# A change to a kernel

A Trainium2 kernel in raw Bass. Each change is traced through the code before it is run; then its result is given, and at the end why.

## The inputs

From the reference program:

~~~python
kernel_name = 'mk_decoder_postln_d1_seqx_r2_d645f7'
~~~

The reference program's inputs, by name, type and shape:

~~~text
x: float32 [32, 100, 512]
ctx_1024: float32 [32, 722, 512]
L0_attn_Wq: float32 [512, 512]
L0_attn_Wk: float32 [512, 512]
L0_attn_Wv: float32 [512, 512]
L0_attn_Wo: float32 [512, 512]
L0_attn_bo: float32 [512]
L0_attn_w: float32 [16]
L0_attn_v: float32 [16]
L0_xattn_Wq: float32 [512, 512]
L0_xattn_bq: float32 [512]
L0_xattn_Wk: float32 [512, 512]
L0_xattn_bk: float32 [512]
L0_xattn_Wv: float32 [512, 512]
L0_xattn_bv: float32 [512]
L0_xattn_Wo: float32 [512, 512]
L0_xattn_bo: float32 [512]
L0_ffn_w_gate: int32 [1536, 512]
L0_ffn_w_up: int32 [1536, 512]
L0_ffn_w_down: int32 [512, 1536]
~~~

## The kernel

This version passes the check below. Parts that the changes do not touch are left out, as marked.

~~~python
from contextlib import ExitStack
import math
import concourse.bass as bass
from concourse import mybir
B, T, S, D, H = 32, 100, 722, 512, 16
HD = D // H
F = 1536
P = 128
KD = D // P
KF = F // P
N = B * T
GT = 640
NG = N // GT
TT = GT // P
HALF = GT // 2
HALF_P = P // 2
QUADS = H // 4
QT = 4 * T
# ... lines 19 to 31 left out
def wait(eng, sem, value):
    if isinstance(value, int) and value <= 0:
        return
    eng.wait_ge(sem, value)
def wait_apart(eng, sem, value, passed):
    wait(eng, sem, value)
    eng.sem_inc(passed, 1)
# ... lines 39 to 59 left out
    def load(sp, which=every):
# ... lines 61 to 77 left out
def phase_self_attention(nc, sem, passed, xT, wq, wk, wv, w, v, v_d, o_d, x, bo, bq, x1_d, cq_d, raws, cross_w,
# ... lines 79 to 81 left out
    UNITS = 2 * HALVES + TT
    TOTAL = NG * UNITS
# ... lines 84 to 93 left out
    LAST_UNITS = 28
    with ExitStack() as ctx, ExitStack() as of_attention, ExitStack() as of_units, ExitStack() as of_outputs:
        def sb(name, shape, dt=F32):
            return of_attention.enter_context(nc.sbuf_tensor("A_" + name, shape, dt))
        def right(held, name, shape, dt=F32):
            return held.enter_context(nc.sbuf_tensor(name, shape, dt, side="right"))
        def unit_sb(name, shape, dt=F32):
            return right(of_units, "A_" + name, shape, dt)
        def out_sb(name, shape, dt=F32):
            return right(of_outputs, "C_" + name, shape, dt)
# ... lines 104 to 106 left out
        ident = cross_w("ident", [P, P], F32)
        minus_half = cross_w("minus_half", [P, 1], F32)
        largest = cross_w("biggest1", [P, 1], F32), cross_w("biggest_all", [P, 1], F32), cross_w("inexact", [P, 1], I32)
        W = [Split(unit_sb, n, [P, KD, D]) for n in ("wq", "wk", "wv")]
        wv_raw = unit_sb("wv_raw", [P, KD, D])
        xraw = unit_sb("xraw", [P, KD, GT])
        xs = [Split(unit_sb, f"x{i}", [P, KD, GT]) for i in range(2)]
# ... lines 114 to 117 left out
        rhat = sb("rhat", [T, H, T])
# ... lines 119 to 128 left out
        ps_t, ps_o = psum("ps_t"), psum("ps_o")
        ps_a = [psum(f"ps_a{i}") for i in range(2)]
        ps_u = [*ps_a, ps_t]
        first_loaded = [sem("A_first_loaded0"), sem("A_first_loaded1")]
        x_loaded, x_high, x_low = sem("A_x_loaded"), sem("A_x_high"), sem("A_x_low")
        first_high, first_low = sem("A_first_high"), sem("A_first_low")
        wq_loaded = [sem(f"A_wq_loaded{m}") for m in range(KD)]
        w_loaded = [None, *[sem(f"A_w_loaded{n}") for n in (1, 2)]]
        w_high, w_low, rows_loaded = sem("A_w_high"), sem("A_w_low"), sem("A_rows_loaded")
        next_loaded, consts = sem("A_next_loaded"), sem("A_consts")
        arg_done, arg_exp, rhat_step, rhat_done = (sem("A_" + n) for n in ("arg_done", "arg_exp", "rhat_step", "rhat_done"))
        unit_done, unit_out = sem("A_unit_done"), sem("A_unit_out")
        v_stored = [sem(f"A_v_stored{i}") for i in range(V_RING)]
        v_loaded = [sem(f"A_v_loaded{i}") for i in range(3)]
        s_done, rel_done, max_done = (sem("A_" + n) for n in ("s_done", "rel_done", "max_done"))
        exp_done, inv_done, norm_done = (sem("A_" + n) for n in ("exp_done", "inv_done", "norm_done"))
# ... lines 145 to 151 stand in the diff
            r -= 0 if h == 0 else HALVES + 2
            return r // KD, r % KD, h
        def units_before(s):
            return min(TOTAL, BEFORE + -(-TOTAL * s // B))
        def slot(s, i):
            first, last = units_before(s), units_before(s + 1)
            return range(min(first + i, last), min(first + i + 1, last) if i < 3 else last)
        def in_ring(t):
            return t // HALF % RING * HALF + t % HALF
        def scored_before(n):
            return -(-(n - RING + 1) * HALF // T)
        def beyond(n):
            first = n * HALF // T * T
            return first + T - n * HALF if n % RING == 0 and 0 < first < n * HALF else 0
        def last_unit(b):
            g, r = divmod(b * T + T - 1, GT)
            return UNITS * g + (HALVES - 1 if r < HALF else 2 * HALVES + 1)
        assert units_before(LAST_UNITS) < units_before(LAST_UNITS + 1) == TOTAL
        for s in range(B):
            g, r = divmod(s * T + T - 1, GT)
            assert units_before(s) > last_unit(s)
            assert units_before(s + 1) > UNITS * g + V_UNIT[r // P]
        assert all(beyond(n) <= EXTRA for n in range(2 * NG))
        bo_b, bq_c = out_sb("bo_b", [P, D]), out_sb("bq_c", [P, KD])
        oraw, os = out_sb("oraw", [P, KD, GT]), Split(out_sb, "o", [P, KD, GT])
        xb = out_sb("xb", [P, TT, D])
        r = [out_sb(f"r{i}", [P, D]) for i in range(2)]
        stats = [out_sb(f"stats{i}", [P, 6]) for i in range(2)]
# ... lines 180 to 187 stand in the diff
        x1s = Split(out_sb, "x1s", [P, KD, GT])
        ints = [out_sb(f"ints{j}", [P, F], I32) for j in range(3)]
        cross = [Split(cross_w, n, [P, KD, D]) for n in ("cross_wk", "cross_wv")]
        ctx_at = nc.sbuf_base
        ctx0 = Split(lambda n, shape, dt: nc.alloc_sbuf_tensor_at(n, shape, dt, offset=ctx_at + (n[-3:] == "low") * 4 * KD * S),
                     "D_ctx0", [P, KD, S])
        ctx0_raw = [staging[k // 2][:, :, :].rearrange("p k n -> p (k n)")[:, k % 2 * S:(k % 2 + 1) * S] for k in range(KD)]
        ctx0_loaded, ctx0_high, ctx0_low = sem("C_ctx0_loaded"), sem("C_ctx0_high"), sem("C_ctx0_low")
        ps_y, ps_tx = ps_a, [ps_s[:, 0, :], ps_s[:, 1, :]]
        ps_q = [ps_s[:, 2, :], ps_s[:, 3, :], ps_t[:, :], ps_o[:, :]]
        b_loaded = sem("C_b_loaded")
        w_loaded_c = [sem("C_w_loaded0"), sem("C_w_loaded1")]
        w_high_c, w_low_c = sem("C_w_high"), sem("C_w_low")
        o_loaded = sem("C_o_loaded")
        o_high, o_low = sem("C_o_high"), sem("C_o_low")
        xb_loaded, xb_done = sem("C_x_loaded"), sem("C_xb_done")
        y_done, r_done, stat_done, mv_done, eps_done = (sem("C_" + n) for n in
                                                        ("y_done", "r_done", "stat_done", "mv_done", "eps_done"))
        rstd_done, x1_done, x1_stored = sem("C_rstd_done"), sem("C_x1_done"), sem("C_x1_stored")
# ... lines 207 to 211 left out
        assert KD <= NG - 1
        with nc.Block() as block:
            c_load, c_high, c_low = split_weights([r.rearrange("(k p) n -> p k n", p=P) for r in raws], norm_w + cross,
                                                  [t[:, :, :] for t in staging], w_loaded_c, w_high_c, w_low_c, present=2)
            @block.sync
            def _(sp):
                x_cols = xT.rearrange("(k p) t -> p k t", p=P)
                o_tiled = o_d.rearrange("(m p) t -> p m t", p=P)
                def load_x(g):
# ... lines 221 to 223 left out
                    sp.dma_start(xraw[:, :, :], x_cols[:, :, col(g * GT, GT)]).then_inc(x_loaded, 16)
# ... lines 225 to 230 left out
                def load_v(b):
                    n = (b * T + T - 1) // P
                    wait(sp, pv_done, b - 2)
                    sp.wait_ge(v_stored[n % V_RING], 16 * (n // V_RING + 1))
                    sp.dma_start(vs[b % 3][:, :], v_d[col(b * T, T), :]).then_inc(v_loaded[b % 3], 16)
                def move(b):
                    sp.wait_ge(turn_done, 2 * (b + 1))
                    wait(sp, pv_done, b - 1)
# ... lines 239 to 248 left out
                def load_o(g):
                    wait(sp, o_low, TT * g)
                    sp.dma_start(oraw[:, :, :], o_d.rearrange("(k p) t -> p k t", p=P)[:, :, col(g * GT, GT)])\
                      .then_inc(o_loaded, 16)
                def load_x1(g):
                    wait(sp, r_done, TT * g)
                    sp.dma_start(xb[:, :, :], x[col(g * GT, GT), :].rearrange("(i p) n -> p i n", p=P))\
                      .then_inc(xb_loaded, 16)
                def store(g):
                    sp.wait_ge(x1_done, TT * (g + 1))
                    sp.dma_start(x1_d[col(g * GT, GT), :].rearrange("(i p) n -> p i n", p=P), x1[:, :, :])\
                      .then_inc(x1_stored, 16)
                def store_q(g):
                    for m in range(KD):
                        sp.wait_ge(qf_done, QU * g + 2 * (m + 1))
                        sp.dma_start(cq_d.rearrange("(m p) t -> p m t", p=P)[:, m, col(g * GT, GT)],
                                     qo[:, m, :]).then_inc(q_stored, 16)
# ... lines 266 to 284 left out
                    sp.dma_start(dst[:, :], row.rearrange("(a h) -> a h", a=1).broadcast_to([T, H])).then_inc(rows_loaded, 16)
                sp.dma_start(wv_raw[:, :, :], wv.rearrange("(k p) n -> p k n", p=P)).then_inc(w_loaded[2], 16)
                load_x(1)
                sp.wait_ge(w_low, KD)
                for m in range(4):
                    sp.dma_start(staging[0][HD * m:HD * (m + 1), :, :],
                                 next_w[0][col(m * P, P), :].rearrange("(j d) n -> d j n", j=4)).then_inc(next_loaded, 16)
                def first_outputs(i):
                    sp.dma_start(oraw[:, :, i * P:(i + 1) * P],
                                 o_d.rearrange("(k p) t -> p k t", p=P)[:, :, i * P:(i + 1) * P]).then_inc(o_loaded, 16)
                def first_x(i):
                    sp.dma_start(xb[:, i, :], x[i * P:(i + 1) * P, :]).then_inc(xb_loaded, 16)
                stored = 0
                for s in range(B + 3):
# ... lines 299 to 304 stand in the diff
                        load_x((s + 4) // 6 + 1)
                    if s >= 4:
# ... lines 307 to 334 stand in the diff
                for i in range(2):
                    sp.wait_ge(o_stored[i], 16 * (B // 2))
                sp.sem_inc(b_freed, 1)
                load_o(2)
                c_load(sp, [2, 3])
                load_ints(0)
                for g in range(NG - 1):
                    if g + 2 < NG:
                        load_x1(g + 2)
                    store(g + 1)
                    if g + 3 < NG:
                        load_o(g + 3)
                    store_q(g)
                    if g + 1 < KD:
                        load_ints(g + 1)
                    if g == 2:
                        sp.wait_ge(w_low_c, 4 * KD)
# ... lines 352 to 354 left out
                sp.wait_ge(x1_stored, 16 * NG)
                store_q(NG - 1)
            @block.gpsimd
            def _(pool):
                pool.iota(dist_i[:, :], [[-1, T]], base=0, channel_multiplier=1).then_inc(consts, 1)
                pool.memset(ident[:, :], 0.0).then_inc(consts, 1)
                pool.wait_ge(consts, 2)
                pool.affine_select(out=ident[:, :], in_=ident[:, :], compare_op=ALU.not_equal, fill=1.0,
                                   base=0, pattern=[[-1, P]], channel_multiplier=1).then_inc(consts, 1)
                def split_x(g, k):
                    if k == 0:
                        wait(pool, unit_done, UNITS * (g - 1))
# ... lines 367 to 372 left out
                    pool.wait_ge(inv_done, 2 * b + half + 1)
                    part = e[b % 2][0:T, HH * half:HH * (half + 1), 0:T]
                    pool.tensor_tensor(part, part, inv[:, half, :].unsqueeze(2).broadcast_to([T, HH, T]), ALU.mult)\
                        .then_inc(norm_done, 1)
                def copy_diagonal(b, splits):
                    pool.wait_ge(turn_done, 2 * (b + 1))
                    wait(pool, pv_done, b - 1)
                    pool.wait_ge(norm_done, 2 * (b + 1))
                    pool.wait_ge(x_low, splits)
                    for a in range(BLOCKS):
                        rows = slice(32 * a, 32 * (a + 1))
                        pool.tensor_copy(pT[b % 2][rows, a, :, :], turned[rows, a, :, :]).then_inc(diag_done, 1)
                    pool.wait_ge(diag_done, BLOCKS * (b + 1))
                def add_bias(g, i):
# ... lines 387 to 392 stand in the diff
                pool.memset(pT[1][:, :, :, :], 0.0).then_inc(cleared, 1)
                second = slice(HALF, GT)
                pool.wait_ge(first_loaded[1], 16)
                pool.wait_ge(w_low, KD)
                pool.tensor_copy(xs[0][0][:, :, second], xraw[:, :, second]).then_inc(x_high, 1)
                pool.wait_ge(x_high, 1)
                pool.tensor_tensor(xs[0][1][:, :, second], xraw[:, :, second], xs[0][0][:, :, second].bitcast(F32),
                                   ALU.subtract).then_inc(x_low, 1)
                for k in range(KD - 1):
                    split_x(1, k)
                pool.wait_ge(rhat_step, 2 * QUADS + 1)
                pool.affine_select(out=rhat[:, :, :], in_=rhat[:, :, :], compare_op=ALU.is_ge, fill=-MASK,
                                   base=0, pattern=[[0, H], [-1, T]], channel_multiplier=1).then_inc(rhat_done, 1)
                split_x(1, KD - 1)
                pool.memset(pT[0], 0.0).then_inc(cleared, 1)
# ... lines 408 to 432 stand in the diff
                    pool.wait_ge(ctx0_high, k + 1)
                    pool.tensor_tensor(ctx0[1][:, k, :], ctx0_raw[k], ctx0[0][:, k, :].bitcast(F32), ALU.subtract)\
                        .then_inc(ctx0_low, 1)
                pool.wait_ge(ctx0_low, KD)
            @block.scalar
            def _(act):
                def high_w(n, k):
                    if n == 0:
                        act.wait_ge(wq_loaded[k], 16)
                        tile = slice(k * P, (k + 1) * P)
                        act.activation(W[0][0][:, :, tile], staging[0][:, :, tile], ACT.Copy).then_inc(w_high, 1)
                        return
                    raw = (staging[1], wv_raw)[n - 1]
                    act.wait_ge(w_loaded[n], 16)
                    act.activation(W[n][0][:, k, :], raw[:, k, :], ACT.Copy).then_inc(w_high, 1)
                def table_exp(m):
# ... lines 449 to 452 left out
                    heads = rhat[:, 4 * m:4 * m + 4, :]
                    act.activation(heads, heads, ACT.Exp).then_inc(arg_exp, 1)
                def take_unit(u):
                    g, r = divmod(u, UNITS)
                    act.wait_ge(unit_done, u + 1)
# ... lines 458 to 478 left out
                def take_result(b):
                    act.wait_ge(pv_done, b + 1)
# ... lines 481 to 483 left out
                def high_o(g, i):
                    cols = slice(i * P, (i + 1) * P)
                    act.wait_ge(o_loaded, 16 * (g + TT))
                    wait(act, y_done, TT * (g - 1) + i + 1)
                    act.activation(os[0][:, :, cols], oraw[:, :, cols], ACT.Copy).then_inc(o_high, 1)
# ... lines 489 to 498 left out
                    high_w(0, k)
                for k in range(KD):
                    high_w(1, k)
                for u in range(units_before(0)):
                    take_unit(u)
                    if u < KD:
                        high_w(2, u)
                    if 1 <= u <= QUADS:
                        table_exp(u - 1)
                for s in range(B + 3):
                    b, c = s - 3, s - 1
                    for i in range(4):
                        if 0 <= c < B and i < 2:
                            exps(c, i)
                        for u in slot(s, i):
# ... lines 514 to 531 stand in the diff
                        high_x1(g, i)
                    if g + 2 < NG:
                        for i in range(TT):
                            high_o(g + 2, i)
                    if g == 0:
                        act.wait_ge(b_freed, 1)
                        act.wait_ge(pv_done, B)
                        c_high(act, [2, 3])
                act.wait_ge(ctx0_loaded, 16 * KD)
                for k in range(KD):
                    act.activation(ctx0[0][:, k, :], ctx0_raw[k], ACT.Copy).then_inc(ctx0_high, 1)
                act.wait_ge(ctx0_high, KD)
            @block.vector
            def _(dve):
                def low_w(n):
# ... lines 547 to 558 left out
                def table_arguments(m):
# ... lines 560 to 565 left out
                    for i in range(4):
                        h = 4 * i + m
                        dve.tensor_scalar(rhat[:, 4 * m + i, :], dist[:, :], wb[:, h:h + 1], vb[:, h:h + 1],
                                          ALU.mult, ALU.add).then_inc(arg_done, 1)
                def table_rest(m):
                    heads, done = rhat[:, 4 * m:4 * m + 4, :], 2 * m
# ... lines 572 to 578 left out
                    for i in range(4):
                        h = 4 * i + m
                        last = dve.tensor_scalar(rhat[:, 4 * m + i, :], rhat[:, 4 * m + i, :], ev[:, h:h + 1], None, ALU.mult)
                    last.then_inc(rhat_step, 1)
                def scale(b):
                    dve.wait_ge(s_done, b + 1)
                    wait(dve, turn_done, 2 * (b - 1))
                    dve.scalar_tensor_tensor(
                        e[b % 2][0:T, :, 0:T].rearrange("p (a m) t -> p a m t", a=4),
                        ps_s[0:T, :, 0:QT].rearrange("p a (m t) -> p a m t", t=T), FLOOR,
                        rhat[:, :, :].rearrange("p (a m) t -> p a m t", a=4), ALU.max, ALU.mult).then_inc(rel_done, 1)
# ... lines 590 to 596 left out
                    dve.wait_ge(exp_done, H * b + HH * (half + 1))
                    wait(dve, norm_done, 2 * (b - 1) + half + 1)
                    dve.reciprocal(inv[:, half, :], rowsum[:, half, :]).then_inc(inv_done, 1)
                def turn_blocks(b, half):
                    dve.wait_ge(norm_done, 2 * b + half + 1)
                    wait(dve, moved, 16 * MOVES * b)
                    wait(dve, diag_done, BLOCKS * b)
                    dve.transpose(turned[:, :, HH * half:HH * (half + 1), :].rearrange("p j h r -> p h j r"),
                                  e[b % 2][:, HH * half:HH * (half + 1), :].rearrange("p h (j r) -> p h j r", r=32))\
                       .then_inc(turn_done, 1)
                def low_o(g, i):
                    cols = slice(i * P, (i + 1) * P)
                    dve.wait_ge(o_high, TT * g + i + 1)
                    dve.wait_ge(o_loaded, 16 * (g + TT))
                    dve.tensor_tensor(os[1][:, :, cols], oraw[:, :, cols], os[0][:, :, cols].bitcast(F32),
# ... lines 612 to 619 stand in the diff
                                      ALU.subtract, ALU.mult).then_inc(x1_done, 1)
                def norm_tile(g, i):
                    n = TT * g + i
                    s = n % 2
                    dve.wait_ge(y_done, n + 1)
                    dve.wait_ge(xb_done, n + 1)
                    wait(dve, x1_done, n - 1)
                    dve.tensor_tensor(r[s][:, :], ps_y[s][:, :], xb[:, i, :], ALU.add).then_inc(r_done, 1)
                    dve.wait_ge(r_done, n + 1)
                    dve.bn_stats(stats[s][:, :], r[s][:, :]).then_inc(stat_done, 1)
                    wait_apart(dve, stat_done, n + 1, passed)
                    dve.bn_aggr(mv[s][:, :], stats[s][:, :]).then_inc(mv_done, 1)
                    dve.wait_ge(mv_done, n + 1)
                    dve.tensor_scalar(var_eps[s][:, :], mv[s][:, 1:2], EPS, None, ALU.add).then_inc(eps_done, 1)
                    if i:
                        normalise(n - 1)
                    if i == TT - 1:
                        normalise(n)
# ... lines 638 to 656 left out
                def scale_q(g):
                    for u in range(QU):
# ... lines 659 to 662 left out
                        dve.tensor_scalar(qo[:, u // 2, u % 2 * HALF:(u % 2 + 1) * HALF], ps_q[u % 4][:, 0:HALF],
                                          bq_c[:, u // 2:u // 2 + 1], ISQ, ALU.add, ALU.mult).then_inc(qf_done, 1)
                        if u in TURN_AFTER and g + 2 < NG:
                            low_o(g + 2, TURN_AFTER[u])
                        if u in (1, 4, 7) and g < KD:
                            look_at_ints(g, u // 3)
                dve.wait_ge(first_loaded[0], 16)
                for k in range(KD):
                    dve.wait_ge(first_high, k + 1)
                    dve.tensor_tensor(xs[0][1][:, k, 0:HALF], xraw[:, k, 0:HALF], xs[0][0][:, k, 0:HALF].bitcast(F32),
                                      ALU.subtract).then_inc(first_low, 1)
                low_w(0)
                low_w(1)
                for m in range(QUADS):
                    table_arguments(m)
                low_w(2)
                for m in range(QUADS):
                    table_rest(m)
                dve.wait_ge(rhat_done, 1)
                dve.wait_ge(cleared, 3)
                for s in range(1, B + 2):
# ... lines 684 to 697 stand in the diff
                        if b >= 0:
# ... lines 699 to 709 stand in the diff
                    for i in range(TT):
                        low_x1(g, i)
                        if g + 1 < NG:
                            norm_tile(g + 1, i)
                    scale_q(g)
                    if g == 0:
                        c_low(dve, [2, 3])
            @block.tensor
            def _(pe):
                def unit(u):
                    g, r = divmod(u, UNITS)
                    x, out = xs[g % 2], ps_u[u % 3]
                    wait(pe, unit_out, u - 2)
                    if g == 0:
# ... lines 724 to 728 left out
                    if r in V_UNIT:
                        i = V_UNIT.index(r)
                        pe.wait_ge(w_low, 3 * KD)
                        products(pe, out[:, 0:D], SPLIT, KD,
                                 lambda a, k: x[a][:, k, i * P:(i + 1) * P],
                                 lambda a, k: W[2][a][:, k, :]).then_inc(unit_done, 1)
# ... lines 735 to 737 left out
                    products(pe, out[:, 0:HALF], SPLIT, KD,
                             lambda a, k: W[which][a][:, k, m * P:(m + 1) * P],
                             lambda a, k: x[a][:, k, h * HALF:(h + 1) * HALF]).then_inc(unit_done, 1)
# ... lines 741 to 750 left out
                def weighted_sum(b):
# ... lines 752 to 760 left out
                    last.then_inc(pv_done, 1)
                def project_o(g, i):
                    n = TT * g + i
                    pe.wait_ge(o_low, n + 1)
                    wait(pe, r_done, n - 1)
                    products(pe, ps_y[n % 2][:, :], SPLIT, KD,
                             lambda a, k: os[a][:, k, i * P:(i + 1) * P],
                             lambda b, k: norm_w[0][b][:, k, :]).then_inc(y_done, 1)
                def transpose_x1(g, i):
                    n = TT * g + i
                    pe.wait_ge(x1_done, n + 1)
                    wait(pe, tl_done, n - 1)
                    for k in range(KD):
                        last = pe.transpose(ps_tx[n % 2][:, k * P:(k + 1) * P], x1[:, i, k * P:(k + 1) * P],
                                            ident[:, :])
                    last.then_inc(tx_done, 1)
                def project_q(g):
                    pe.wait_ge(tl_done, TT * (g + 1))
                    for u in range(QU):
                        n, m, h = QU * g + u, u // 2, u % 2
                        wait(pe, qf_done, n - 3)
# ... lines 782 to 795 stand in the diff
                pe.wait_ge(consts, 3)
                for s in range(B + 2):
                    for i in range(4):
                        for u in slot(s, i):
                            unit(u)
                        if i == (0 if s > LAST_UNITS else 2) and s < B:
                            scores(s)
                        if s > LAST_UNITS:
# ... lines 804 to 819 stand in the diff
                    project_q(g)
    return cross, ident, minus_half, *largest, ctx0, q_stored
def phase_cross_and_feed_forward(nc, sem, passed, ctxT, cq_d, held, bk, bv, o_d, x1_d, wo, bo, w_gate, w_up, w_down, biggest, out):
    ST = -(-S // P)
    LAST = S - (ST - 1) * P
    PARTS = 3
    PART = -(-S // PARTS)
    BANK_HALF = 256
    HALVES = ((0, 362), (362, S))
    PAIRS = H // 2
    KU = 2 * QUADS
    BLOCKS = P // 32
    QB = T // BLOCKS
    RUN = ST * 32
    FOURS = (B - 2) // 4
# ... lines 835 to 851 left out
    with ExitStack() as ctx:
        W, ident, minus_half, biggest1, biggest_all, inexact, ctx0, q_stored = held
# ... lines 854 to 868 left out
        inputs.at = odd_at
# ... lines 870 to 888 left out
        acts = Split(even, "E_acts", [P, KD, GT])
        acts_raw = Region(even.at - 4 * KD * GT, even.at)("E_acts_raw", [P, KD, GT])
# ... lines 891 to 901 left out
        var_eps = {n: even("E_var_eps_" + n, [P, 1]) for n in "ab"}
        rstd = {n: even("E_rstd_" + n, [P, 1]) for n in "ab"}
# ... lines 904 to 906 left out
        oraw = first("E_oraw", [P, KD, GT])
# ... lines 908 to 912 left out
        hs = Split(hidden, "E_hidden", [P, KF, GT])
# ... lines 914 to 924 left out
        ps_t = [psum(f"E_ps_t{i}") for i in range(2)]
# ... lines 926 to 929 left out
        b_loaded, consts = sem("D_b_loaded"), sem("D_consts")
        c_loaded = [sem("D_c_loaded0"), sem("D_c_loaded1")]
        c_high, c_low = sem("D_c_high"), sem("D_c_low")
# ... lines 933 to 941 left out
        pv_done, o_done = sem("D_pv_done"), sem("D_o_done")
# ... lines 943 to 977 left out
        turn, unit_count, before = {}, {}, []
# ... lines 979 to 1016 left out
        eps_done = {n: sem("E_eps_" + n) for n in "ab"}
        rstd_done = {n: sem("E_rstd_" + n) for n in "ab"}
# ... lines 1019 to 1023 left out
        def groups(eng, body):
            body(0)
            with eng.Fori(1, NG - 1) as g:
# ... lines 1027 to 1040 left out
        with nc.Block() as block:
            @block.sync
            def _(sp):
# ... lines 1044 to 1046 left out
                def load_ctx(b, k):
                    wait(sp, c_low, KD * b + k - 1)
# ... lines 1049 to 1064 left out
                def move(quad):
                    sp.wait_ge(turn_done, 4 * quad + 4)
                    wait(sp, pv_done, quad - 1)
# ... lines 1068 to 1073 left out
                def load_o(g):
                    if later(g):
                        sp.wait_ge(o_low, split_before(g))
                    sp.dma_start(oraw[:, :, :], eo_rows[:, :, col(g * GT, GT)]).then_inc(o_loaded, 16)
# ... lines 1078 to 1091 left out
                def load_first_outputs():
                    sp.wait_ge(u_done, max(unit_count[i] for i in unit_count if i[1] == B - 2))
                    sp.wait_ge(c_low, KD * B)
                    sp.dma_start(wo_raw[:, :, :], wo.rearrange("(k p) n -> p k n", p=P)).then_inc(wo_loaded, 16)
                    for par in range(2):
                        sp.wait_ge(stored[par], 16 * (GT * 2 // T // 2 + 1))
                    sp.dma_start(acts_raw[:, :, :], eo_rows[:, :, 0:GT]).then_inc(o_loaded, 16)
# ... lines 1099 to 1101 left out
                sp.dma_start(bk_c[:, :], bk).then_inc(b_loaded, 16)
                sp.dma_start(bv_c[:, :], bv).then_inc(b_loaded, 16)
                load_ctx(1, 0)
                load_ctx(1, 1)
                sp.wait_ge(q_stored, 64 * NG)
# ... lines 1107 to 1144 left out
                load_o(1)
# ... lines 1146 to 1152 left out
                def body(g, ahead=True):
                    for i in range(TT):
                        load_x1(g + 1, i)
                        if i == 0 and ahead:
                            load_o(g + 2)
                        store_out(g, i)
                body(0)
                with sp.Fori(1, NG - 2) as g:
                    body(g)
                body(NG - 2, ahead=False)
                for i in range(TT):
                    store_out(NG - 1, i)
                sp.wait_ge(out_stored[0], 16 * ((TT + 1) // 2) * NG)
                sp.wait_ge(out_stored[1], 16 * (TT // 2) * NG)
            @block.gpsimd
            def _(pool):
# ... lines 1169 to 1178 left out
                def split_piece(b, k):
# ... lines 1180 to 1182 left out
                    pool.tensor_copy(cs[b % 2][0][:, k, :], craw[k % 2][:, :]).then_inc(c_high, 1)
                    pool.wait_ge(c_high, KD * b + k + 1)
                    pool.tensor_tensor(cs[b % 2][1][:, k, :], craw[k % 2][:, :],
                                       cs[b % 2][0][:, k, :].bitcast(F32), ALU.subtract).then_inc(c_low, 1)
# ... lines 1187 to 1197 left out
                def add_bias(g, i):
                    if later(g):
                        pool.wait_ge(x1_loaded[i % 2], 16 * slot_count(g, i) + 16)
                    else:
                        pool.wait_ge(x1_loaded[i % 2], 16 * slot_count(1, i % 2))
                    rows = x1_rows(g, i)
                    pool.tensor_tensor(rows, rows, bo_b[:, :], ALU.add).then_inc(x1b_done, 1)
                def rstd_of(name, n):
                    pool.wait_ge(eps_done[name], n + 1)
                    wait(pool, normed[name], n)
                    pool.tensor_tensor(rstd[name][:, :], var_eps[name][:, :], minus_half[:, :], ALU.pow)\
                        .then_inc(rstd_done[name], 1)
                def low_h(g):
                    for u in range(HU):
# ... lines 1212 to 1214 left out
                        if not later(g) and u in TURNED_FREE:
                            pool.wait_ge(pv_done, TURNED_FREE[u] + 1)
# ... lines 1217 to 1225 left out
                def body(g):
                    low_h(g)
                    for i in range(TT):
                        add_bias(g + 1, i)
                        rstd_of("b", TT * g + i)
                        rstd_of("a", TT * (g + 1) + i)
                pool.memset(tails_raw[:, :, :], 0.0).then_inc(t_clear, 1)
                pool.wait_ge(q_stored, 64 * NG)
# ... lines 1234 to 1255 left out
                for i in range(3):
                    add_bias(0, i)
                normalise_first(MAIN)
                rstd_of("a", 0)
                normalise_first(MAIN + 1)
                add_bias(0, 3)
                rstd_of("a", 1)
                normalise_first(STEPS - 2)
                rstd_of("a", 2)
                normalise_first(STEPS - 1)
                rstd_of("a", 3)
                add_bias(0, 4)
                rstd_of("a", 4)
                groups(pool, body)
                low_h(NG - 1)
                for i in range(TT):
                    rstd_of("b", TT * (NG - 1) + i)
            @block.scalar
            def _(act):
# ... lines 1275 to 1280 left out
                def take_values(b, i):
                    rows = P if i < ST - 1 else LAST
                    act.wait_ge(u_done, unit_count["v", b, i])
                    if i == 0:
                        wait(act, pv_done, QUADS * (b - 1))
# ... lines 1286 to 1303 left out
                def move_diagonal(s):
                    quad = s // 2 - 1
                    act.wait_ge(turn_done, 4 * quad + 4)
                    wait(act, pv_done, quad - 1)
# ... lines 1308 to 1311 left out
                act.sem_inc(c_high, KD)
                act.wait_ge(q_stored, 64 * NG)
                act.wait_ge(consts, 8)
                act.wait_ge(b_loaded, 32)
# ... lines 1316 to 1332 left out
                def high_o(g):
                    act.wait_ge(o_loaded, 16 * g + 16)
                    if later(g):
                        act.wait_ge(gu_done, HU * g)
                    for i in range(TT):
                        cols = slice(i * P, (i + 1) * P)
                        act.activation(acts[0][:, :, cols], oraw[:, :, cols], ACT.Copy).then_inc(o_high, 1)
                def high_x2(g, i):
                    act.wait_ge(t_done, TT * g + i + 1)
                    act.activation(acts[0][:, :, i * P:(i + 1) * P],
                                   ps_t[i % 2][:, :].rearrange("p (k c) -> p k c", k=KD), ACT.Copy)\
                       .then_inc(th_done, 1)
                def silu_and_high(g, convert):
                    def high(u):
                        c, h = unit(u)
                        if not later(g) and u == 0:
                            act.wait_ge(s_done, QUADS * B)
                            act.wait_ge(pv_done, QUADS * (B - 1))
# ... lines 1351 to 1382 left out
                def with_weights(tile):
# ... lines 1384 to 1386 left out
                    def body(g):
                        silu_and_high(g, convert)
                        high_o(g + 1)
# ... lines 1390 to 1402 left out
                    silu_and_high(NG - 1, convert)
# ... lines 1404 to 1409 left out
            def _(dve):
# ... lines 1411 to 1427 left out
                def take_result(quad):
                    b, m = quad // QUADS, quad % QUADS
                    dve.wait_ge(pv_done, quad + 1)
# ... lines 1431 to 1434 left out
                dve.sem_inc(c_low, KD)
                dve.tensor_reduce(biggest1[:, :], biggest[:, :], AX.X, ALU.max).then_inc(all_max, 1)
                dve.memset(of_head[:, :, PARTS - 1, PART - 1:PART], FAR).then_inc(consts, 1)
                dve.wait_ge(b_loaded, 32)
# ... lines 1439 to 1456 left out
                def add_and_stats(name, n, add):
# ... lines 1458 to 1464 left out
                    dve.tensor_scalar(var_eps[name][:, :], mv[name][:, 1:2], EPS, None, ALU.add)\
                       .then_inc(eps_done[name], 1)
                def normalise(name, n, dst):
                    dve.wait_ge(rstd_done[name], n + 1)
                    dve.tensor_scalar(dst, r[name][:, :], mv[name][:, 0:1], rstd[name][:, 0:1],
# ... lines 1470 to 1483 left out
                def low_o(g):
                    for i in range(TT):
                        cols = slice(i * P, (i + 1) * P)
                        dve.wait_ge(o_high, split_before(g) + i + 1)
                        dve.wait_ge(o_loaded, 16 * g + 16)
                        dve.tensor_tensor(acts[1][:, :, cols], oraw[:, :, cols], acts[0][:, :, cols].bitcast(F32),
                                          ALU.subtract).then_inc(o_low, 1)
                def low_x2(g, i):
# ... lines 1492 to 1494 left out
                    dve.tensor_tensor(acts[1][:, :, i * P:(i + 1) * P],
                                      ps_t[i % 2][:, :].rearrange("p (k c) -> p k c", k=KD),
# ... lines 1497 to 1509 left out
                def body(g):
                    gate(g)
                    low_o(g + 1)
# ... lines 1513 to 1548 left out
                gate(NG - 1)
                for i in range(TT):
                    third_sum(NG - 1, i, (ps_d, ps_y)[i % 2])
                    third_norm(NG - 1, i)
            @block.tensor
            def _(pe):
                def keys_unit(b, u):
                    m, (first, end) = u // 2, HALVES[u % 2]
                    if u == 0:
                        pe.wait_ge(c_low, KD * (b + 1))
# ... lines 1559 to 1598 left out
                def weighted_sum(quad):
# ... lines 1600 to 1612 left out
                    last.then_inc(pv_done, 1)
                last = QUADS * B - 1
                def project_o(g, i):
                    n = TT * g + i
                    if later(g):
                        pe.wait_ge(o_low, split_before(g) + i + 1)
                    elif i == 0:
                        pe.wait_ge(o_low, KD)
                        pe.wait_ge(wo_low, KD)
                        pe.wait_ge(k_done, KU * B)
                        pe.wait_ge(v_done, values_taken(B))
                        pe.wait_ge(o_done, TAIL)
                    wait(pe, sum_done["a"], n)
                    products(pe, ps_y[:, :], SPLIT, KD, lambda a, k: acts[a][:, k, i * P:(i + 1) * P],
                             lambda a, k: wos[a][:, k, :]).then_inc(y_done, 1)
                def transpose_x2(g, i):
# ... lines 1629 to 1631 left out
                    for k in range(KD):
                        last = pe.transpose(ps_t[i % 2][:, k * P:(k + 1) * P], x2[:, i, k * P:(k + 1) * P],
                                            ident[:, :])
                    last.then_inc(t_done, 1)
                def feed_forward(w, view):
# ... lines 1637 to 1657 left out
                    def down(g, i, out=ps_d):
# ... lines 1659 to 1666 left out
                        if out is ps_y:
                            pe.wait_ge(sum_done["a"], TT * NG)
                        wait(pe, sum_done["b"], n - (1 if isinstance(g, int) and g == NG - 1 and i else 0))
# ... lines 1670 to 1672 left out
                    def body(g):
                        gate_and_up(g)
                        for i in range(TT):
                            down(g, i)
                            project_o(g + 1, i)
# ... lines 1678 to 1682 left out
                    project_o(0, 3)
                    transpose_x2(0, 1)
                    project_o(0, 4)
# ... lines 1686 to 1688 left out
                    gate_and_up(NG - 1)
                    for i in range(TT):
                        down(NG - 1, i, (ps_d, ps_y)[i % 2])
# ... lines 1692 to 1701 left out
                project_o(0, 0)
                project_o(0, 1)
                scores(last)
                weighted_sum(last - 3)
                project_o(0, 2)
# ... lines 1707 to 1714 left out
        def sem(name):
            return ctx.enter_context(nc.semaphore(name))
# ... lines 1717 to 1760 left out
~~~

## The check

Each version is built for the chip and then run in the instruction-level simulator with its race detector on. The run must end, and the outputs must be finite and agree with the reference within bounds. A version can fail by a data race, a semaphore race, a deadlock, NaN or inf, wrong values, a read of memory that it has not written, or a refusal by the build. The simulator fills memory that was never written with NaN and refuses most reads of bytes that still belong to an earlier tile. The race detector takes semaphore waits and drains, with what follows from them, as order. Queue order serves between TensorE's matmuls and transposes, except in the row-tile case below; on another engine it does not order a compute instruction's write after an earlier compute instruction's read, whatever the distance. It also counts as data races, when nothing orders them, two engines on one PSUM bank and 32-partition quadrant, reads included; two matmuls from different row tiles of one tiling mode into one bank and quadrant; and two Pool instructions in which different Q7 cores both read or both write the same 16 partitions, the cores being counted from each operand's start partition. A wait on an engine's compute instruction covers its earlier compute instructions. Most reads of SBUF or PSUM bytes last written under another tensor's name are refused, padding included.

## Change 1, to the kernel above

~~~diff
--- before.py
+++ after.py
@@ -145,7 +145,7 @@
         turn_done, pv_done, o_done = (sem("A_" + n) for n in ("turn_done", "pv_done", "o_done"))
         moved, diag_done, cleared = sem("A_moved"), sem("A_diag_done"), sem("A_cleared")
         o_stored = [sem("A_o_stored0"), sem("A_o_stored1")]
-        a_freed, b_freed = sem("A_freed"), sem("B_freed")
+        xwq_loaded, b_freed = sem("A_xwq_loaded"), sem("B_freed")
         ARGS = 2 + H
         def block_of(r):
             h = 0 if r < HALVES else 1
@@ -180,8 +180,8 @@
         mv = [out_sb(f"mv{i}", [P, 2]) for i in range(2)]
         var_eps = [out_sb(f"var_eps{i}", [P, 1]) for i in range(2)]
         rstd = [out_sb(f"rstd{i}", [P, 1]) for i in range(2)]
+        qo = out_sb("qo", [P, KD, GT])
         x1 = out_sb("x1", [P, TT, D])
-        qo = out_sb("qo", [P, KD, GT])
         piece_max = out_sb("piece_max", [P, 3])
         norm_w = [Split(lambda n, shape, dt: right(of_outputs, n, shape, dt), n, [P, KD, D]) for n in ("self_wo", "cross_wq")]
         of_attention.close()
@@ -299,6 +299,10 @@
                     while stored < units_before(s):
                         store_unit(stored)
                         stored += 1
+                    if s == LAST_UNITS + 1:
+                        sp.wait_ge(unit_done, TOTAL)
+                        for i in range(TT):
+                            first_outputs(i)
                     if 1 <= s < B + 1:
                         load_v(s - 1)
                     if s in (2, 8, 14):
@@ -307,28 +311,18 @@
                         store_o(s - 4)
                     if 2 <= s < B + 2:
                         move(s - 2)
-                    if s == LAST_UNITS + 1:
-                        sp.wait_ge(unit_done, TOTAL)
+                    if s == LAST_UNITS + 2:
                         for i in range(V_RING):
                             sp.wait_ge(v_stored[i], 16 * ((TT * NG - i + V_RING - 1) // V_RING))
-                        sp.sem_inc(a_freed, 1)
                         sp.dma_start(staging[1][:, :, :], next_w[1].rearrange("(k p) n -> p k n", p=P))\
-                          .then_inc(next_loaded, 16)
-                        first_outputs(0)
-                        first_outputs(1)
-                    if s == LAST_UNITS + 2:
-                        for i in range(2, TT):
-                            first_outputs(i)
-                    if s == LAST_UNITS + 3:
+                          .then_inc(xwq_loaded, 16)
                         sp.dma_start(bo_b[:, :], bo.rearrange("(a n) -> a n", a=1).broadcast_to([P, D]))\
                           .then_inc(b_loaded, 16)
                         sp.dma_start(bq_c[:, :], bq).then_inc(b_loaded, 16)
-                        first_x(0)
-                        first_x(1)
+                        for i in range(TT):
+                            first_x(i)
                     if s == LAST_UNITS + 4:
-                        for i in range(2, TT):
-                            first_x(i)
-                load_o(1)
+                        load_o(1)
                 store_o(B - 1)
                 load_x1(1)
                 store(0)
@@ -387,6 +381,11 @@
                     if i == 0:
                         pool.wait_ge(xb_loaded, 16 * (g + TT))
                     pool.tensor_tensor(xb[:, i, :], xb[:, i, :], bo_b[:, :], ALU.add).then_inc(xb_done, 1)
+                def rstd_of(n):
+                    pool.wait_ge(eps_done, n + 1)
+                    wait(pool, x1_done, n - 1)
+                    pool.tensor_tensor(rstd[n % 2][:, :], var_eps[n % 2][:, :], minus_half[:, :], ALU.pow)\
+                        .then_inc(rstd_done, 1)
                 pool.memset(minus_half[:, :], -0.5).then_inc(consts, 1)
                 for tile in e:
                     pool.memset(tile[:, :, :], 0.0).then_inc(cleared, 1)
@@ -408,25 +407,42 @@
                 pool.wait_ge(cleared, 4)
                 splits = 1 + KD
                 for s in range(1, B + 2):
+                    if s in (B - 2, B - 1):
+                        pool.wait_ge(w_low_c, 2 * (s - (B - 3)))
+                    if s == B:
+                        pool.wait_ge(xb_done, 2)
+                    if s == B + 1:
+                        pool.wait_ge(rstd_done, 2)
                     if s >= 2:
                         copy_diagonal(s - 2, splits)
                     if s <= B:
                         normalise(s - 1, 0)
+                        if s == B:
+                            rstd_of(0)
                         normalise(s - 1, 1)
                     for g in range(2, NG):
                         if 0 <= s - (6 * g - 8) < KD:
                             split_x(g, s - (6 * g - 8))
                             splits += 1
-                pool.wait_ge(b_loaded, 32)
-                for g in range(NG):
+                    if s in (B - 3, B - 2):
+                        c_low(pool, [0], (range(2), range(2, KD))[s - (B - 3)])
+                    if s == B - 1:
+                        pool.wait_ge(b_loaded, 32)
+                        add_bias(0, 0)
+                        add_bias(0, 1)
+                    if s == B:
+                        add_bias(0, 2)
+                        rstd_of(1)
+                add_bias(0, 3)
+                rstd_of(2)
+                add_bias(0, 4)
+                rstd_of(3)
+                rstd_of(4)
+                for g in range(1, NG):
                     add_bias(g, 0)
                     add_bias(g, 1)
                     for i in range(TT):
-                        n = TT * g + i
-                        pool.wait_ge(eps_done, n + 1)
-                        wait(pool, x1_done, n - 1)
-                        pool.tensor_tensor(rstd[n % 2][:, :], var_eps[n % 2][:, :], minus_half[:, :], ALU.pow)\
-                            .then_inc(rstd_done, 1)
+                        rstd_of(TT * g + i)
                         if i + 2 < TT:
                             add_bias(g, i + 2)
                 for k in range(KD):
@@ -514,18 +530,23 @@
                             take_unit(u)
                         if b >= 0 and i == 2:
                             take_result(b)
-                    if s == B - 2:
-                        act.wait_ge(a_freed, 1)
-                        act.wait_ge(next_loaded, 80)
+                    if s == LAST_UNITS:
+                        act.wait_ge(next_loaded, 64)
                         c_high(act, [0], range(2))
-                    if s == B - 1:
+                    if s == LAST_UNITS + 1:
                         c_high(act, [0], range(2, KD))
-                    if s == B:
-                        for i in range(TT):
+                        high_o(0, 0)
+                        high_o(0, 1)
+                    if s == LAST_UNITS + 2:
+                        for i in range(2, TT):
                             high_o(0, i)
+                    if s in (B - 1, B):
+                        act.wait_ge(xwq_loaded, 16)
+                        c_high(act, [1], (range(2), range(2, KD))[s - (B - 1)])
                     if s == B + 1:
-                        c_high(act, [1])
-                for i in range(TT):
+                        high_o(1, 0)
+                        high_o(1, 1)
+                for i in range(2, TT):
                     high_o(1, i)
                 for g in range(NG):
                     for i in range(TT):
@@ -612,8 +633,6 @@
                                       ALU.subtract).then_inc(o_low, 1)
                 def normalise(n):
                     dve.wait_ge(rstd_done, n + 1)
-                    if n == 0:
-                        dve.wait_ge(pv_done, B - 1)
                     if n >= TT and n % TT == 0:
                         dve.wait_ge(x1_stored, 16 * (n // TT))
                     dve.tensor_scalar(x1[:, n % TT, :], r[n % 2][:, :], mv[n % 2][:, 0:1], rstd[n % 2][:, 0:1],
@@ -684,14 +703,14 @@
                     b, c = s - 2, s - 1
                     if c < B:
                         scale(c)
-                    if s == B + 1:
-                        dve.wait_ge(a_freed, 1)
-                        dve.wait_ge(next_loaded, 80)
-                        c_low(dve, [0], range(2))
+                    if s == B - 2:
+                        low_o(0, 0)
+                        low_o(0, 1)
+                    if s == B - 1:
+                        for i in range(2, TT):
+                            low_o(0, i)
                     if b >= 0:
                         invert_sums(b, 1)
-                    if s == B + 1:
-                        c_low(dve, [0], range(2, KD))
                     for half in range(2):
                         if c < B:
                             maximum(c, half)
@@ -699,11 +718,19 @@
                             turn_blocks(b, half)
                     if c < B:
                         invert_sums(c, 0)
-                for i in range(TT):
-                    low_o(0, i)
+                    if s == B:
+                        norm_tile(0, 0)
+                        norm_tile(0, 1)
+                    if s == B + 1:
+                        low_o(1, 0)
+                        norm_tile(0, 2)
+                        low_o(1, 1)
+                        norm_tile(0, 3)
+                dve.wait_ge(xwq_loaded, 16)
+                dve.wait_ge(w_low_c, KD)
                 c_low(dve, [1])
-                for i in range(TT):
-                    norm_tile(0, i)
+                norm_tile(0, 4)
+                for i in range(2, TT):
                     low_o(1, i)
                 dve.wait_ge(b_loaded, 32)
                 for g in range(NG):
@@ -782,14 +809,15 @@
                         products(pe, ps_q[u % 4][:, 0:HALF], SPLIT, KD,
                                  lambda a, k: norm_w[1][a][:, k, m * P:(m + 1) * P],
                                  lambda b, k: x1s[b][:, k, h * HALF:(h + 1) * HALF]).then_inc(q_done, 1)
+                FIRST_OUTPUT_AT = {(B - 1, 1): 0, (B - 1, 3): 1, (B, 1): 2, (B, 3): 3, (B + 1, 2): 4}
                 def between(s, i):
-                    if s == B + 1 and i > 1:
-                        if i == 2:
+                    if (s, i) in FIRST_OUTPUT_AT:
+                        if FIRST_OUTPUT_AT[s, i] == 0:
                             pe.wait_ge(w_low_c, KD)
-                        project_o(0, i - 2)
+                        project_o(0, FIRST_OUTPUT_AT[s, i])
                     elif i < 3:
                         wait(pe, unit_out, TOTAL)
-                        pe.matmul(ps_a[i % 2][0:T, 0:QT], ident[0:T, 0:T], rhat[:, 0:4, :].rearrange("p m t -> p (m t)"),
+                        pe.matmul(ps_t[0:T, 0:QT], ident[0:T, 0:T], rhat[:, 0:4, :].rearrange("p m t -> p (m t)"),
                                   start=True, stop=True)
                 for u in range(units_before(0)):
                     unit(u)
@@ -804,16 +832,15 @@
                             between(s, i)
                         if i == 1 and s >= 3:
                             weighted_sum(s - 3)
-                project_o(0, 2)
+                project_o(1, 0)
                 weighted_sum(B - 1)
-                for i in range(3, TT):
-                    project_o(0, i)
+                project_o(1, 1)
                 pe.wait_ge(rel_done, B)
                 pe.wait_ge(o_done, B)
                 for g in range(NG):
                     for i in range(TT):
                         transpose_x1(g, i)
-                        if g + 1 < NG:
+                        if g + 1 < NG and (g > 0 or i > 1):
                             project_o(g + 1, i)
                     if g == 0:
                         pe.wait_ge(w_low_c, 2 * KD)
~~~

### Trace

1. Hunks in order.
 - Semaphore `a_freed` is replaced by `xwq_loaded`.
 - `qo` and `x1` swap places in the right-hand stack.
 - sync: `first_outputs` (all five) moves to the head of s=29. The `staging[1]` load, the bias loads and `first_x` move to s=30. `load_o(1)` moves into s=32.
 - gpsimd: new `rstd_of`; `c_low(pool,[0])` at s=29,30; `add_bias` and `rstd_of` at s=31,32 and after the loop, with fences ahead of `copy_diagonal`.
 - scalar: `c_high [0]` at s=28,29; `high_o(0)` at 29,30; `c_high [1]` at 31,32; `high_o(1,0..1)` at 33.
 - vector: the `pv_done` wait in `normalise` is removed; `low_o(0)` at s=30,31; norm tiles 0..3 at s=32,33.
 - tensor: `project_o(0,*)` at (31,1),(31,3),(32,1),(32,3),(33,2); filler goes to `ps_t`; `project_o(1,0..1)` moves before the transposes.

2. Space. The swap exchanges two tiles of 4·640·4 = 5·512·4 = 10240 bytes, so the total and the offsets after them stay.

3. Which bytes does early code overwrite? From the first unit tile on, the printed unit tiles are: W 0–48 KiB, `wv_raw` 48–56, `xraw` 56–66, xs0 66–86, xs1 86–106. Output tiles: `bo_b` 0–2, `oraw` 2–12, `os` 12–32, `xb` 32–42, `r` 42–46, then small tiles, `qo` about 46–56, `x1` about 56–66, self_wo about 66–82, cross_wq about 82–98. Lines 114 to 117 and 119 to 128 are left out, so further tiles or aliases are not visible.

4. Is self_wo written while PE still reads xs0? Scalar calls `c_high(act, [0], range(2))` at s=28 without `a_freed`. It follows the loop `for u in slot(s, i)`, and the assert `units_before(LAST_UNITS + 1) == TOTAL` makes s=28 take the last unit. `act.wait_ge(unit_done, u + 1)` with u=TOTAL-1 therefore precedes it. PE has finished W and xs, and the earlier split writes precede PE. `high_o(0,*)` is covered likewise, and `first_outputs` has its own `sp.wait_ge(unit_done, TOTAL)`.

5. Removed `a_freed` also carried the `v_stored` waits. They now stand before the `staging[1]` load at s=30, so `c_high [1]`, `first_x` and later work inherit them. `first_outputs` and self_wo do not. The printed layout has the W and xs tiles there; where the V ring lies is left out.

6. Removed `dve.wait_ge(pv_done, B - 1)`. `x1` used to cover `wv_raw` bytes and now covers `xraw` with a sliver of xs0. `xraw`'s last readers, the splits of group 4, precede the last unit. `qo` takes the former place and is written only in `scale_q`, after the transposes, and those follow `weighted_sum(B - 1)` on PE. On printed names the removal matches the swap.

7. `next_loaded` falls from 80 to 64: four `staging[0]` DMAs of 16. The fifth DMA has its own `xwq_loaded`. The full counts are waited for. `o_loaded` is 80 for group 0 and 96 for group 1.

8. `w_low_c` has two incrementing engines. Pool adds 2+2 for weight 0; Vector runs `dve.wait_ge(w_low_c, KD)` before `c_low(dve, [1])`. The values 1..4 belong to Pool and 5..8 to Vector, so no wait can be met by either. Operands are SBUF, legal for Pool. Whether `c_low` waits for `w_high_c` inside is in left-out lines; Pool's s=29 and 30 pieces match Scalar's s=28 and 29.

9. Q7 cores: `copy_diagonal` uses operands starting at 32a, so full-width Pool instructions before it need a fence. s=30 waits `w_low_c` 2 and s=31 waits 4. s=32 waits `xb_done` 2, covering both biases. s=33 waits `rstd_done` 2, covering `rstd_of(0)`, `normalise(31,1)`, `add_bias(0,2)`, `rstd_of(1)`. Afterwards `diag_done` closes each copy.

10. Deadlock around s=32? Pool: `normalise(31,0)`, `rstd_of(0)`, `normalise(31,1)`. `rstd_of(0)` needs eps 1 from `norm_tile(0,0)`, after Vector's `invert_sums(31,0)`. That tile needs y_done 1 (PE (31,1), needing o_low 1 from Vector s=30 and `w_low_c` 4 from Pool s=30) and xb_done 1 (Pool s=31). `norm_tile(0,1)` then needs rstd 1, which Pool gives before blocking on `normalise(31,1)`. Vector s=33 inverts that half. The chain advances.

11. PE (32,1) `project_o(0,2)` waits r_done 1 ahead of `weighted_sum(29)`. Does `norm_tile(0,0)` need pv 30? Its predecessors need exps(31), turn(30), move(29) and diag through 29; move(29) needs pv 28. Not circular.

12. s=33. Scalar's `high_o(1,0)` follows `take_result(30)`, which needs `weighted_sum(30)` at PE (33,1), before `project_o(0,4)`. That sum needs move(30), which sync issues before `load_o(1)`, and copy 30 at Pool s=32. `load_o(1)` needs o_low 5 from Vector s=31. Vector's `low_o(1,0)` then proceeds; `norm_tile(0,2)` gives r_done 3 for `project_o(0,4)`. `norm_tile(0,3)` needs xb 4, which Pool adds after copy 31.

13. Tail of PE: `project_o(1,0)` is n=5, needing o_low 6 and r_done 4, both from Vector s=33. `project_o(1,1)` needs o_low 7 and r_done 5; `norm_tile(0,4)` gives r_done 5 after `c_low(dve,[1])`, whose highs come at Scalar s=31,32. In g=0, i=2 `project_o(1,2)` needs r_done 6: `norm_tile(1,0)` follows `low_x1(0,0)`, fed by transpose 0 already issued. Project order remains n=0..24, so y_done counts hold.

14. PSUM: `project_o` writes `ps_a`; Scalar's reads of units there precede the filler's `wait(pe, unit_out, TOTAL)` at s=29. The filler no longer touches `ps_a`, so it cannot overwrite y tiles; `ps_t` has no live reader. The r_done waits free each slot before reuse.

15. `os` reuse: `high_o(1,i)` waits y_done i+1, and Vector's low waits o_high. `o_d` columns of groups 0 and 1 end by batch 12, stored long before s=29; Scalar's ring reuse of the output tiles is in left-out lines.

16. No printed line yields a fault. The riskiest new access is the early self_wo and `os` write over W and xs, closed by `act.wait_ge(unit_done, u + 1)` for u=TOTAL-1. The remaining doubt is unseen aliases under the moved tiles. The forecast is a pass.

Verdict before the run: it passes the check (chance of passing: 79 in 100).

### Result

The version passed the check. It also gave the right result on a Trainium2 chip.

## Why change 1 passed

A near version failed with a data race:

~~~text
RaceCondition: Serialization hazard (Pool instruction with Q7 core 2 reading SBUF partitions 32-47 then Pool instruction with Q7 core 0 reading SBUF partitions 32-47): the earlier instruction is Pool instruction #220 and engine Pool is only synchronized with Pool instructions through #218 when the current instruction issues; two Q7 cores both reading, or both writing, the same 16 SBUF partitions at the same time can corrupt data and hang the Pool engine (seen on trn2 hardware). Make the Pool engine wait for the earlier instruction's completion before it issues the current one.
Earlier instruction:
[cut]
~~~

From that version to this one:

~~~diff
--- before.py
+++ after.py
@@ -408,8 +408,16 @@
                 splits = 1 + KD
                 for s in range(1, B + 2):
+                    if s in (B - 2, B - 1):
+                        pool.wait_ge(w_low_c, 2 * (s - (B - 3)))
+                    if s == B:
+                        pool.wait_ge(xb_done, 2)
+                    if s == B + 1:
+                        pool.wait_ge(rstd_done, 2)
                     if s >= 2:
                         copy_diagonal(s - 2, splits)
                     if s <= B:
                         normalise(s - 1, 0)
+                        if s == B:
+                            rstd_of(0)
                         normalise(s - 1, 1)
                     for g in range(2, NG):
@@ -425,5 +433,4 @@
                     if s == B:
                         add_bias(0, 2)
-                        rstd_of(0)
                         rstd_of(1)
                 add_bias(0, 3)
~~~

The place where the near version broke is the Pool stream. `copy_diagonal` uses operands that start at partitions 0, 32, 64 and 96, so in the copies that start at 32, 64 and 96 its Q7 cores map differently from those of the full-width `c_low`, `add_bias` and `rstd_of` now placed before it. Its `norm_done` wait reaches only the `normalise` calls issued ahead of them.

The near version lacked the fences. Its message shows core 2 reading partitions 32-47, then core 0 reading the same ones, with Pool synchronized only through #218 while #220 was outstanding. The message does not name the pair. Likely it is the second `c_low` piece of s=29 and the start-32 copy at s=30. The message gives the rule.

Here `pool.wait_ge(w_low_c, 2 * (s - (B - 3)))`, `pool.wait_ge(xb_done, 2)` and `pool.wait_ge(rstd_done, 2)` close the four iterations s=30 to 33.

The moved `rstd_of(0)` guards a second place. In the near version it followed `normalise(31, 1)`, which waits for `inv_done` 64 from Vector's s=33. Vector's `norm_tile(0, 1)` at s=32 waits for `rstd_done` 1 first. By the code that is a cycle; no run shows it. Placing `rstd_of(0)` between the two halves breaks it.

The trace in hindsight. The forecast was right. Steps 9 and 10 decided it: step 9 pairs each fence with the Pool instructions before `copy_diagonal`, and step 10 sees that Pool gives rstd 1 before blocking on `normalise(31,1)`. Their counts hold: `w_low_c` 2 and 4, `xb_done` 2, `rstd_done` 2. 

Steps 3, 5, 6, 8 and 15 leaned on left-out lines: the tiles of the attention phase, the V ring, what else the removed `pv_done` wait protected, the waits inside `c_low`, and Scalar's ring reuse. The simulator pass settles that no race or stale read was found there under the check; the correct chip run is separate evidence. Step 16 called the self_wo and `os` overwrite the riskiest access, whereas the near run broke in the Pool stream, where the fences that step 9 checks were missing.

To carry over. When full-width Pool work is moved in front of Pool instructions that start at another partition, check that a completion wait covers the last moved instruction, and that each moved instruction does not sit behind a wait that its own result must release.
